# A change to a kernel

A Trainium2 kernel in raw Bass. Each change is traced through the code before it is run; then its result is given, and at the end why.

## The inputs

From the reference program:

~~~python
kernel_name = 'mk_xattn_ffn_d1_seqx_r8_e41e6f'
_drawn_inputs = setup_inputs
def setup_inputs(seed: int=0):
    np.random.seed(seed)
    _w = jnp.asarray
    def _rec_inputs():
        import jax
        import jax.numpy as jnp
        _rk = jax.random.key(seed)
        x = 7.22e-05 + 1 * jax.random.normal(jax.random.fold_in(_rk, 1), (32, 64, 256), jnp.float32)
        _lenS = 64 - jax.random.randint(jax.random.fold_in(_rk, 7), (32,), 0, max(1, 64 // 4) + 1, jnp.int32)
        _lenS2 = 64 - jax.random.randint(jax.random.fold_in(_rk, 8), (32,), 0, max(1, 64 // 4) + 1, jnp.int32)
        _ctx_2048P = jax.random.normal(jax.random.fold_in(_rk, 11), (32, 16, 256), jnp.float32)
        _ctx_2048c = jax.random.dirichlet(jax.random.fold_in(_rk, 511), 0.3 * jnp.ones((16,), jnp.float32), (32, 64))
        _ctx_2048t = jnp.einsum('bsk,bkd->bsd', _ctx_2048c, _ctx_2048P)
        _ctx_2048t = _ctx_2048t * jax.lax.rsqrt(jnp.mean(jnp.square(_ctx_2048t)) + 1e-12) * 0.953939
        ctx_2048 = 4.13588e-05 + 0.999923 * (_ctx_2048t + 0.3 * jax.random.normal(jax.random.fold_in(_rk, 611), (32, 64, 256), jnp.float32))
        return (x, ctx_2048)
    x, ctx_2048 = _rec_inputs()
    def _L0_xattn_setup():
        import jax, jax.numpy as jnp
        import numpy as np
        N_HEAD = 8
        key = jax.random.key(seed)
        k1, k2, k3 = jax.random.split(key, 3)
        b, d, m = (4, 128, 256)
        c, n = (128, 256)
        q = jax.random.normal(k1, (b, d, m), dtype=jnp.float32)
        k = jax.random.normal(k2, (d // d * b, d, n), dtype=jnp.float32).reshape(b, d, n)
        v = jax.random.normal(k3, (b, c, n), dtype=jnp.float32)
        return {'q': q, 'k': k, 'v': v}
    _L0_xattn_all = _L0_xattn_setup()
    _L0_xattn_in = {k: v for k, v in _L0_xattn_all.items() if k in ()}
    del _L0_xattn_all
    def _L0_ffn_setup():
        import jax, jax.numpy as jnp
        import numpy as np
        NUM_EXPERTS = 8
        TOP_K = 2
        EMB = 256
        MLP = 512
        B, S = (4, 128)
        key = jax.random.key(seed)
        ks = jax.random.split(key, 5)
        scale_x = 1.0
        return {'x': jax.random.normal(ks[0], (B, S, EMB), dtype=jnp.float32), 'gate_kernel': jax.random.normal(ks[1], (EMB, NUM_EXPERTS), dtype=jnp.float32) / np.sqrt(EMB), 'w0_kernel': jax.random.normal(ks[2], (NUM_EXPERTS, EMB, MLP), dtype=jnp.float32) / np.sqrt(EMB), 'w1_kernel': jax.random.normal(ks[3], (NUM_EXPERTS, EMB, MLP), dtype=jnp.float32) / np.sqrt(EMB), 'wo_kernel': jax.random.normal(ks[4], (NUM_EXPERTS, MLP, EMB), dtype=jnp.float32) / np.sqrt(MLP)}
    _L0_ffn_all = _L0_ffn_setup()
    _L0_ffn_in = {k: v for k, v in _L0_ffn_all.items() if k in ('gate_kernel', 'w0_kernel', 'w1_kernel', 'wo_kernel')}
    del _L0_ffn_all
    return {'x': x, 'ctx_2048': ctx_2048, 'L0_ffn_gate_kernel': _L0_ffn_in['gate_kernel'], 'L0_ffn_w0_kernel': _L0_ffn_in['w0_kernel'], 'L0_ffn_w1_kernel': _L0_ffn_in['w1_kernel'], 'L0_ffn_wo_kernel': _L0_ffn_in['wo_kernel']}
def setup_inputs(seed=0):
    import zlib
    import numpy as np
    out = dict(_drawn_inputs(seed))
    spreads = {}
    factors = {}
    for name, (base, spread) in spreads.items():
        noise = np.random.default_rng([zlib.crc32(name.encode()), seed]).standard_normal(out[name].shape)
        drawn = base * np.exp(spread * noise) if base else spread * noise
        out[name] = jnp.asarray(drawn.astype(out[name].dtype))
    for name, factor in factors.items():
        out[name] = (out[name] * factor).astype(out[name].dtype)
    return out
~~~

## The kernel

This version passes the check below. Parts that the changes do not touch are left out, as marked.

~~~python
import concourse.bass as bass
from concourse import mybir
from contextlib import ExitStack
def xattn_ffn_kernel(nc, x, ctx_in, gate_w, w0, w1, wo, out):
    f32 = mybir.dt.float32
    f16 = mybir.dt.float16
    bf16 = mybir.dt.bfloat16
    i32 = mybir.dt.int32
    u32 = mybir.dt.uint32
    ALU = mybir.AluOpType
    ACT = mybir.ActivationFunctionType
    AX = mybir.AxisListType
    P = 128
    B, S, M = x.shape
    HD = 8
    T = B * S // P
    ST = T // 2
# ... lines 18 to 23 left out
    KR = 2 * HR
    MXP = 2
    MXR = 2 * MXP
    MXSCALE = 2.0 ** 14
    LEAD = 10
    PTN = 8
    UNROLL = 6
    LOOPS = (T - 4) // UNROLL
    E, _, F = w0.shape
    TOPK = 2
    KC, FC = M // P, F // P
# ... lines 35 to 41 stand in the diff
            order.append(("max", 0))
        if p == 7:
            order.append(("max", 1))
# ... lines 45 to 49 left out
    pos = {k: n for n, k in enumerate(order)}
    ctx = ExitStack()
    with ctx:
        def sb(name, shape, dt=f32):
            return ctx.enter_context(nc.sbuf_tensor(name, shape, dt))
        def sem(name):
            return ctx.enter_context(nc.semaphore(name))
# ... lines 57 to 60 left out
        c_rows = ctx_in.rearrange("(t c) r m -> t (c r) m", c=2)
        q_stack = nc.dram_tensor("q_stack", [ST, 2, QPARTS, KPARTS, P // 2, 2, M], f16).ap()
        k_stack = nc.dram_tensor("k_stack", [ST, 2, KPARTS, P // 2, 2, M], bf16).ap()
# ... lines 64 to 75 stand in the diff
        v_sb = sb("v_sb", [P, 2, M])
        ident = sb("ident", [P, P])
        identh = sb("identh", [P, P], f16)
# ... lines 79 to 83 left out
        res = sb("res", [P, 2, M])
        normed = sb("normed", [P, 2, M])
        qpart = sb("qpart", [P, QPARTS, 2, M], f16)
        kpart = sb("kpart", [P, KPARTS, 2, M], bf16)
        Q = [sb(f"Q{i}", [KR + MXR, PAIRS, M], f16) for i in range(3)]
        K = [sb(f"K{i}", [KR + MXR, 2, PAIRS, M], bf16) for i in range(3)]
        mx = sb("mx", [P, 2, 2, 2, 4])
        mp = sb("mp", [P, 2, 2, 2, MXP, 4], f16)
        mrow = sb("mrow", [MXR * 4, 2, M], f16)
        vT = [sb(f"vT{i}", [P, 2, G, HD + 1]) for i in range(3)]
        pt = sb("pt", [P, PTN, 2, M])
        pvs = sb("pvs", [P, 4, 2, M])
# ... lines 96 to 104 stand in the diff
        iota_e = sb("iota_e", [P, E])
        iota_s = sb("iota_s", [P, P], f16)
# ... lines 107 to 113 stand in the diff
        gap = sb("gap", [P, T])
        e2 = sb("e2", [P, T])
# ... lines 116 to 123 stand in the diff
        base = sb("base", [P, E])
# ... lines 125 to 131 stand in the diff
        empty = sb("empty", [P, NT])
        row_of = sb("row_of", [P, NT])
        wlow = sb("wlow", [P, NT])
# ... lines 135 to 140 stand in the diff
        n_oh = TOPK * T * NT
        onehot_t = rest[:, 0:n_oh].rearrange("p (k t i) -> p k t i", k=TOPK, t=T)
# ... lines 143 to 151 stand in the diff
        pv_ps = [ctx.enter_context(nc.psum_tensor(f"pv_ps{i}", [P, 2, M], f32)) for i in range(2)]
        q_in = [sem(f"q_in{i}") for i in range(2)]
# ... lines 154 to 157 left out
        fills = sem("fills")
# ... lines 159 to 166 left out
        k_split = sem("k_split")
# ... lines 168 to 181 left out
        rd_out = sem("rd_out")
        num_in = sem("num_in")
# ... lines 184 to 190 stand in the diff
        ln2_done = sem("ln2_done")
        row_out = sem("row_out")
        turned = sem("turned")
# ... lines 194 to 211 left out
        xT_done = sem("xT_done")
        h0_full = sem("h0_full")
# ... lines 214 to 221 stand in the diff
        copied = sem("copied")
        block = ctx.enter_context(nc.Block())
        class Step:
            def __init__(self, i, c):
                self.i, self.c = i, c
                self.t = i * UNROLL + c
                self.s = i * (UNROLL // 2) + c // 2
                self.half1 = self.s + 1
                self.third = i * (UNROLL // 3) + c // 3
                self.par, self.k = c % 2, c % 3
                self.peeled = isinstance(i, int)
            def at(self, d):
                return Step(self.i, self.c + d)
# ... lines 235 to 251 left out
        def cols(a, t, n=1):
            return a[:, bass.ds(t, n), :]
        def flat(a):
            return a.rearrange("p u m -> p (u m)")
        class Slots:
# ... lines 257 to 260 left out
            def at(self, d):
                return Slots(self.i, self.c + d)
            def has(self, d):
                return not self.peeled or 0 <= self.t + d < NT
        def first_of(s):
            return isinstance(s, int)
# ... lines 267 to 279 left out
        def _(sp):
            def load_heads(dst, view, done):
                for t in range(2):
                    for h in range(2):
                        sp.dma_start(dst[64 * h:64 * h + 64, t, :], view[t, h]).then_inc(done[0], 16)
# ... lines 285 to 290 left out
            def store_stack(s):
                sp.wait_ge(k_split, s + 1)
# ... lines 293 to 297 left out
                for h in range(2):
                    half = slice(64 * h, 64 * h + 64)
                    for a in range(QPARTS):
                        sp.dma_start(q_stack[bass.ds(s, 1), h, a].rearrange("o k p u m -> p (o k) (u m)"),
                                     qpart[half, a:a + 1].rearrange("p k u m -> p k (u m)")
                                     .broadcast_to([64, KPARTS, 2 * M])).then_inc(stack_out, 16)
            def load_qk(st):
                sp.wait_ge(stack_out, (st.s + 1) * 96)
                q = q_stack[bass.ds(st.s, 1)].rearrange("o h a b (d p) u m -> (o h a b d) p u m", d=HD)
                sp.dma_start(Q[st.k][0:KR, :, :], q[:, :, st.par, :]).then_inc(qk_in[st.k], 16)
                for h in range(2):
                    k = k_stack[bass.ds(st.s, 1), h].rearrange("o b (d p) u m -> o (b d) p u m", d=HD)
                    for a in range(QPARTS):
                        r = HR * h + HR // 2 * a
                        sp.dma_start(K[st.k][r:r + HR // 2, h, :, :],
                                     k[0, :, :, st.par, :]).then_inc(qk_in[st.k], 16)
            def load_max(st, i, at):
                sp.wait_ge(ring_read, at + 1)
                sp.dma_start(Q[st.k][KR:KR + MXR, 4 * i:4 * i + 4, :], mrow[:, i, :]).then_inc(mrow_in[i], 16)
            def load_v(st):
                sp.dma_start(v_sb[:, st.par, :], c_rows[bass.ds(st.t, 1)].rearrange("o p m -> (o p) m")).then_inc(
# ... lines 319 to 328 left out
            def load_num(s, first):
                if not first:
                    sp.wait_ge(x2_done, s)
                for u in range(2):
                    sp.dma_start(num[:, u, :], acc[bass.ds(s, 1), G * u:G * u + G, 0:HD, :]
                                 .rearrange("o g r m -> (o g) r m")).then_inc(num_in, 16)
                sp.dma_start(xn[:, :, :], x_rows[bass.ds(s, 1)].rearrange("o p u m -> (o p) u m")).then_inc(num_in, 16)
            def scale_hop(s):
                sp.wait_ge(rd_done, s + 1)
                sp.dma_start(rden[bass.ds(s, 1)].rearrange("o g (c m) -> (o g c) m", c=4),
                             rd[:, :]).then_inc(rd_out, 16)
                sp.wait_ge(rd_out, (s + 1) * 16)
# ... lines 341 to 351 stand in the diff
            store_stack(0)
# ... lines 353 to 358 stand in the diff
            load_v(Step(0, 1))
            load_max(Step(0, 0), 0, 0)
            load_max(Step(0, 0), 1, 1)
            def step(st):
                sp.wait_ge(ring_full, ring(st, ("exp", 0)))
                sp.sem_inc(sp_waited, 1)
# ... lines 365 to 370 stand in the diff
                    load_max(st.at(1), 0, ring(st, ("max", 0)))
                if st.past(1) and st.par == 0:
                    load_den(st.at(-2).s)
                    load_num(st.at(-2).s, not st.past(3))
                    scale_hop(st.at(-2).s)
                if st.par == 1 and st.past(1) and st.before(T - 4):
# ... lines 377 to 405 stand in the diff
        @block.gpsimd
        def _(g):
            g.memset(mhalf[:, :], -0.5).then_inc(pool_fill, 1)
            g.memset(ident[:, :], 0.0).then_inc(pool_fill, 1)
            g.memset(identh[:, :], 0.0).then_inc(pool_fill, 1)
            g.wait_ge(pool_fill, 3)
            for m in (ident, identh):
# ... lines 413 to 424 left out
            def split_k(s):
# ... lines 426 to 428 left out
                g.sem_inc(pool_waited, 1)
                g.tensor_tensor(res[:, :, :], k, kpart[:, 0], ALU.subtract).then_inc(k_chain, 1)
                g.wait_ge(k_chain, s * 3 + 2)
                g.sem_inc(pool_waited, 1)
                g.tensor_copy(kpart[:, 1], res[:, :, :]).then_inc(k_chain, 1)
                g.wait_ge(k_chain, s * 3 + 3)
                g.sem_inc(pool_waited, 1)
                g.tensor_tensor(kpart[:, 2], res[:, :, :], kpart[:, 1], ALU.subtract).then_inc(k_split, 1)
            def split_q(s):
                q = cols(q_sb, s * 2, 2)
                g.tensor_copy(qpart[:, 0], q).then_inc(q_chain, 1)
                g.wait_ge(q_chain, s + 1)
                g.sem_inc(pool_waited, 1)
                g.tensor_tensor(qpart[:, 1], q, qpart[:, 0], ALU.subtract).then_inc(q_split, 1)
            def residual(s):
                g.wait_ge(num_in, (s + 1) * 80)
                g.tensor_tensor(num[:, :, :], num[:, :, :], rb[:, :, :], ALU.mult).then_inc(prod_done, 1)
                g.wait_ge(prod_done, s + 1)
                g.tensor_tensor(cols(q_sb, s * 2, 2), num[:, :, :], xn[:, :, :], ALU.add).then_inc(x2_done, 1)
                g.wait_ge(x2_done, s + 1)
                g.dma_start(xacc_rows[bass.ds(s, 1)].rearrange("o p u m -> (o p) u m"),
                            cols(q_sb, s * 2, 2)).then_inc(x2_out, 16)
            def prepare(s):
# ... lines 452 to 477 left out
            def gather(sl):
# ... lines 479 to 481 left out
                g.sem_inc(pool_waited, 1)
                g.indirect_dma_start(gx[sl.par], None, xrow, bass.IndirectOffsetOnAxis(ap=gidx[sl.par][:, 0:1], axis=0)
                                     ).then_inc(gx_in[sl.par], 16)
            def scatter(sl):
                g.wait_ge(y_done, sl.t + 1)
                g.wait_ge(y_out, sl.t * 16)
                g.sem_inc(pool_waited, 1)
                g.indirect_dma_start(xacc, bass.IndirectOffsetOnAxis(ap=sidx[sl.par][:, 0:1], axis=0), y_sb[sl.par],
                                     None, compute_op=ALU.add).then_inc(y_out, 16)
            g.wait_ge(row_out, ST * 16)
            g.wait_ge(zero_out, 32)
            g.wait_ge(x2_out, ST * 16)
# ... lines 494 to 502 left out
        def _(a):
            def evac_max(i, n, first):
                a.wait_ge(ring_full, n + 1)
                a.activation(mrow[:, i, :], ring_ps[i][0:MXR * 4, 0, 0:M // 2].bitcast(f16),
                             ACT.Copy).then_inc(ring_read, 1)
            def evac_v(k, j, par, n):
                a.wait_ge(ring_full, n + 1)
                a.activation(vT[k][:, j, :, 0:HD], ring_ps[par][:, 0, 0:P].rearrange("p (g d) -> p g d", d=HD),
                             ACT.Copy).then_inc(ring_read, 1)
            def exp(st, e):
# ... lines 513 to 515 left out
                a.activation(pt[:, e % PTN, :, :], bank(st, ("exp", e))[:, :, :],
                             ACT.Exp, scale=SCALE).then_inc(ring_read, 1)
            def evac_pv(st, b):
                a.wait_ge(pv_full, st.t * 4 + (2 * b + 2))
# ... lines 520 to 525 stand in the diff
            evac_v(0, 0, 0, 2)
            evac_v(0, 1, 1, 3)
            def step(st):
                for what, e in order:
                    if what == "exp":
                        exp(st, e)
                        if e == 3 and st.past(1):
# ... lines 533 to 538 stand in the diff
                            a.wait_ge(mrow_in[e], (st.t + 1) * 16)
                            evac_max(e, n, False)
                        else:
                            evac_v((st.k + 1) % 3, e, pos[(what, e)] % 2, n)
            run_steps(a, step)
# ... lines 544 to 550 stand in the diff
            a.wait_ge(gap_done, ST)
            a.activation(e2[:, :], gap[:, :], ACT.Exp).then_inc(e2_done, 1)
            def evac_x(sl):
# ... lines 554 to 574 stand in the diff
        @block.vector
        def _(v):
# ... lines 577 to 580 left out
            for b in range(2):
                v.memset(pv_ps[b][:, :, :], 0.0).then_inc(dve_fill, 1)
# ... lines 583 to 586 left out
            v.wait_ge(dve_fill, 14)
            for k in range(3):
# ... lines 589 to 594 stand in the diff
                n = b - a
                v.wait_ge(q_in[done], before)
                for t in range(a, b):
                    v.bn_stats(stats[:, t, :], q_sb[:, t, :]).then_inc(ln, 1)
# ... lines 599 to 603 left out
            def ln1_apply(a, b, done):
                v.wait_ge(rstd_done, done + 1)
                for t in range(a, b):
                    last = v.tensor_scalar(q_sb[:, t, :], q_sb[:, t, :], mv[:, t, 0:1], rstd[:, t:t + 1],
                                           ALU.subtract, ALU.mult)
                last.then_inc(qn_done, 1)
# ... lines 610 to 612 left out
            v.tensor_copy(qpart[:, 0], q_sb[:, 0:2, :]).then_inc(q_chain, 1)
            v.wait_ge(q_chain, 1)
            v.tensor_tensor(qpart[:, 1], q_sb[:, 0:2, :], qpart[:, 0], ALU.subtract).then_inc(q_split, 1)
            ln1(2, T, 1, 256)
            ln1_apply(2, T, 1)
            def reduce(n, par, i, j):
                v.wait_ge(max_full, n + 1)
                v.tensor_reduce(mx[:, i, :, :, j], max_ps[par][:, :, :, :], axis=AX.X, op=ALU.max).then_inc(max_read, 1)
            def parts(u, i, n, at):
                v.wait_ge(max_read, n + 1)
                if at is not None:
                    v.wait_ge(ring_full, at + 1)
                v.tensor_scalar(mp[:, i, :, :, 0, :], mx[:, i, :, :, :], -1.0 / MXSCALE, None,
                                ALU.mult).then_inc(mp_chain, 1)
# ... lines 627 to 632 stand in the diff
                    v.wait_ge(rd_out, s * 16)
                v.reciprocal(rd[:, :], den[:, :]).then_inc(rd_done, 1)
# ... lines 635 to 638 left out
            def step(st):
                for p in range(PAIRS):
                    if st.before(T - 2) or (st.before(T - 1) and p + LEAD < 2 * PAIRS):
                        n = st.t * PAIRS + (p + LEAD)
                        reduce(n, p % 2, ((p + LEAD) // 4) % 2, (p + LEAD) % 4)
                        if p % 4 == 1:
                            i = p // 4
                            at = ring(st.at(-1), ("max", i)) if st.past(1) else i
# ... lines 647 to 652 stand in the diff
                v.wait_ge(x2_done, s + 1)
                for u in range(2):
                    v.bn_stats(stats[:, u, :], q_sb[:, bass.ds(s * 2 + u, 1), :].rearrange("p o m -> p (o m)")).then_inc(
                        ln2, 1)
                v.wait_ge(ln2, s * 4 + 2)
                v.sem_inc(dve_waited, 1)
                for u in range(2):
                    v.bn_aggr(mv[:, u, :], stats[:, u, :]).then_inc(ln2, 1)
                v.wait_ge(ln2, s * 4 + 4)
# ... lines 662 to 672 stand in the diff
                    v.max(top[:, u, :], pv_ps[0][:, u, 0:E]).then_inc(top_chain, 1)
                v.wait_ge(top_chain, s * 4 + 2)
                v.tensor_tensor(gap[:, bass.ds(s * 2, 2)], top[:, :, 1], top[:, :, 0], ALU.subtract).then_inc(gap_done, 1)
                for u in range(2):
                    v.max_index(topi[:, u, :], top[:, u, :], pv_ps[0][:, u, 0:E]).then_inc(top_chain, 1)
                v.wait_ge(top_chain, s * 4 + 4)
                v.tensor_copy(chosen[:, :, bass.ds(s * 2, 2)],
                              topi[:, :, 0:TOPK].rearrange("p u k -> p k u")).then_inc(top_done, 1)
# ... lines 681 to 687 left out
            v.wait_ge(top_done, ST)
# ... lines 689 to 702 left out
            v.tensor_copy(rowcount[:, :], scan[src][:, lead + T - 1, :]).then_inc(count_done, 1)
# ... lines 704 to 726 left out
            then(v.tensor_tensor(scan[src][:, lead - 1:lead + T - 1, :], scan[src][:, lead - 1:lead + T - 1, :],
                                 base[:, None, :].broadcast_to([P, T, E]), ALU.add))
            for k in range(TOPK):
                then(v.tensor_tensor(A[:, k], A[:, k], scan[src][:, lead - 1:lead + T - 1, :], ALU.mult))
                then(v.tensor_reduce(slot[:, k, :], A[:, k], axis=AX.X, op=ALU.add))
# ... lines 732 to 736 left out
            then(v.tensor_scalar(wts[:, 0, :], norm[:, :], WSCALE, None, ALU.mult))
            then(v.tensor_tensor(wts[:, 1, :], wts[:, 0, :], e2[:, :], ALU.mult))
            for k in range(TOPK):
# ... lines 740 to 746 stand in the diff
                                     iota_t[:, None, :].broadcast_to([P, T, NT]), ALU.is_equal))
            for c in range(PAY):
                for k in range(TOPK):
                    then(v.tensor_tensor(told[:, c, k], onehot_t[:, k],
                                         pay[:, c, k, :, None].broadcast_to([P, T, NT]), ALU.mult))
            for k in range(TOPK):
# ... lines 753 to 756 left out
            told_ps = pv_ps[0].rearrange("p u m -> p (u m)")[:, 0:PAY * NT].rearrange("p (c i) -> p c i", c=PAY)
# ... lines 758 to 761 left out
            then(v.tensor_scalar(empty[:, :], tok[:, :], 0.0, dump[:, 0:1], ALU.is_equal, ALU.mult))
            then(v.scalar_tensor_tensor(row_of[:, :], tok[:, :], -1.0, empty[:, :], op0=ALU.add, op1=ALU.add))
            v.tensor_copy(tiles_i[0:1, 0:1], tiles_i[0:1, 0:1]).then_inc(slots_done, 1)
            def next_gather(sl):
                if sl.has(-2):
                    v.wait_ge(gx_in[sl.par], (sl.upto - 1) * 16)
                v.tensor_copy(gidx[sl.par][:, :], tok[:, bass.ds(sl.t, 1)]).then_inc(gidx_done, 1)
            next_gather(Slots(0, 0))
            next_gather(Slots(0, 1))
            def experts(sl):
                if sl.has(2):
                    next_gather(sl.at(2))
                if sl.has(0):
# ... lines 775 to 782 stand in the diff
                    if sl.has(-3):
                        v.wait_ge(y_out, (done.t - 1) * 16)
                    v.tensor_copy(sidx[done.par][:, :], row_of[:, bass.ds(done.t, 1)])
                    v.tensor_scalar(y_sb[done.par], pv_ps[done.par][:, 0, :], wslot[:, bass.ds(done.t, 1)], None,
                                    ALU.mult).then_inc(y_done, 1)
            run_slots(v, experts)
        @block.tensor
        def _(pe):
            def scores_max(n, st, p, par, first=False):
# ... lines 792 to 795 left out
                for mt in range(2):
                    for h in range(2):
                        last = nc.tensor.matmul(max_ps[par][:, mt, h, :], lhsT=Q[st.k][0:KR, p, mt * P:(mt + 1) * P],
                                                rhs=K[st.k][0:KR, h, p, :], start=True, stop=True)
                last.then_inc(max_full, 1)
# ... lines 801 to 803 left out
            def turn_max(u, i, n, first=False):
                free_ring(n, first)
                pe.wait_ge(mp_done, u + 1)
                for mt in range(2):
                    last = nc.tensor.transpose(ring_ps[i][0:MXR * 4, 0, 64 * mt:64 * mt + 64].bitcast(f16),
                                               mp[:, i, mt].rearrange("p h r j -> p (h r j)"), identh[:, :])
                last.then_inc(ring_full, 1)
            def turn_v(st, j, par, n):
                free_ring(n)
                if j == 0:
                    pe.wait_ge(v_in[st.par], st.half1 * 16)
                nc.tensor.transpose(ring_ps[par][:, 0, 0:P], v_sb[:, st.par, j * P:(j + 1) * P],
                                    ident[:, :]).then_inc(ring_full, 1)
            def scores_exp(st, e):
# ... lines 818 to 821 left out
                for nt in range(2):
                    last = nc.tensor.matmul(bank(st, ("exp", e))[:, nt, :],
                                            lhsT=K[st.k][0:KR + MXR, h, p, nt * P:(nt + 1) * P],
                                            rhs=Q[st.k][:, p, :], start=True, stop=True)
                last.then_inc(ring_full, 1)
            def pv(st, q):
# ... lines 828 to 830 left out
                for nt in range(2):
                    for j in range(4):
                        last = nc.tensor.matmul(pv_ps[q // 2][32 * j:32 * j + HD + 1, q % 2, :],
                                                lhsT=vT[st.k][:, nt, 4 * q + j, :], rhs=pt[:, (4 * q + j) % PTN, nt, :],
                                                start=(nt == 0), stop=(nt == 1))
                last.then_inc(pv_full, 1)
            pe.wait_ge(consts, 2)
            pe.wait_ge(fills, 1)
# ... lines 839 to 847 left out
            def step(st):
                for p in range(PAIRS):
                    if st.before(T - 2) or (st.before(T - 1) and p + LEAD < 2 * PAIRS):
                        scores_max(st.t * PAIRS + (p + LEAD), st.at((p + LEAD) // PAIRS), (p + LEAD) % PAIRS, p % 2)
                    if st.before(T - 1):
# ... lines 853 to 855 left out
                        if p == 5:
                            for j in range(2):
                                turn_v(st.at(1), j, place(st, ("vt", j)) % 2, ring(st, ("vt", j)))
# ... lines 859 to 862 left out
                    if p == 0 and st.past(1):
                        pv(st.at(-1), 3)
            run_steps(pe, step)
            pv(Step(0, T - 1), 3)
# ... lines 867 to 873 stand in the diff
                    for k in range(KC):
                        last = nc.tensor.transpose(max_ps[0][:, 0, u, k * P:(k + 1) * P],
                                                   normed[:, u, k * P:(k + 1) * P], ident[:, :])
                last.then_inc(turned, 1)
                pe.wait_ge(gT_done, s + 1)
                if not first_of(s):
                    pe.wait_ge(top_done, s)
                for u in range(2):
                    for k in range(KC):
                        last = nc.tensor.matmul(pv_ps[0][:, u, 0:E], lhsT=gT[:, 2 * u + k, :], rhs=gate_sb[:, k, :],
                                                start=(k == 0), stop=(k == KC - 1))
                last.then_inc(logits_full, 1)
# ... lines 886 to 891 left out
            pe.wait_ge(top_done, ST)
            for k in range(TOPK):
                for t in range(T):
                    n = k * T + t
                    pe.wait_ge(told_done, n + 1)
                    last = nc.tensor.matmul(pv_ps[0].rearrange("p u m -> p (u m)")[:, 0:PAY * NT]
                                            .rearrange("p (c i) -> p c i", c=PAY),
                                            lhsT=onehot_s[:, k, t, :], rhs=told[:, :, k, t, :],
                                            start=(n == 0), stop=(n == TOPK * T - 1))
            last.then_inc(slots_full, 1)
            def turn_x(sl):
# ... lines 903 to 950 stand in the diff
                    output(sl.at(-1))
                if sl.has(1):
                    turn_x(sl.at(1))
# ... lines 954 to 971 left out
~~~

## The check

Each version is built for the chip and then run in the instruction-level simulator with its race detector on. The run must end, and the outputs must be finite and agree with the reference within bounds. A version can fail by a data race, a semaphore race, a deadlock, NaN or inf, wrong values, a read of memory that it has not written, or a refusal by the build. The simulator fills memory that was never written with NaN and refuses most reads of bytes that still belong to an earlier tile. The race detector takes semaphore waits and drains, with what follows from them, as order. Queue order serves between TensorE's matmuls and transposes, except in the row-tile case below; on another engine it does not order a compute instruction's write after an earlier compute instruction's read, whatever the distance. It also counts as data races, when nothing orders them, two engines on one PSUM bank and 32-partition quadrant, reads included; two matmuls from different row tiles of one tiling mode into one bank and quadrant; and two Pool instructions in which different Q7 cores both read or both write the same 16 partitions, the cores being counted from each operand's start partition. A wait on an engine's compute instruction covers its earlier compute instructions. Most reads of SBUF or PSUM bytes last written under another tensor's name are refused, padding included.

## Change 1, to the kernel above

~~~diff
--- before.py
+++ after.py
@@ -35,7 +35,10 @@
     NT = B * S * TOPK // P + E - 1
     PAY = 3
     WSCALE = 2.0 ** 12
-    W_LOADS = 2 + LOOPS * UNROLL
+    XS, WS = 2.0 ** 6, 2.0 ** 8
+    UNITS = {1: (0, 1), 2: (2,), 3: (3, 4), 4: (5,), 5: (6,), 6: (7,)}
+    NUNIT = E * 2 // LOOPS
+    WO_HALF = E * FC // 2
     order = []
     for p in range(PAIRS):
         if p == 3:
@@ -64,12 +67,12 @@
         acc = nc.dram_tensor("acc", [ST, 2 * G, HD + 1, M], f32).ap()
         rden = nc.dram_tensor("rden", [ST, 2 * G, M], f32).ap()
         xacc = nc.dram_tensor("xacc", [B * S + P, M], f32).ap()
-        xrow = nc.dram_tensor("xrow", [B * S + 1, M], f32).ap()
+        xrow = nc.dram_tensor("xrow", [B * S + 1, 2 * M], f16).ap()
         xacc_rows = xacc[0:B * S].rearrange("(s u p) m -> s p u m", u=2, p=P)
         xrow_rows = xrow[1:B * S + 1].rearrange("(s u p) m -> s p u m", u=2, p=P)
         q_sb = sb("q_sb", [P, T, M])
-        w0_sb = sb("w0_sb", [P, E * KC, F])
-        w1_sb = sb("w1_sb", [P, E * KC, F])
+        w_sb = [sb(f"w{i}_sb", [P, E * KC, 2, F], f16) for i in range(2)]
+        w_raw = [sb(f"w_raw{i}", [P, KC, F]) for i in range(2)]
         wo_sb = sb("wo_sb", [P, E * FC, M])
         c_sb = wo_sb[:, 0:T, :]
         gate_sb = sb("gate_sb", [P, KC, E])
@@ -96,9 +99,9 @@
         den = sb("den", [P, 2 * M // HD])
         rd = sb("rd", [P, 2 * M // HD])
         rb = sb("rb", [P, 2, M])
+        zero = rb[:, 0]
         num = sb("num", [P, 2, M])
         xn = sb("xn", [P, 2, M])
-        zero = sb("zero", [P, M])
         mone = sb("mone", [P, T])
         tri = sb("tri", [P, P], f16)
         ones = sb("ones", [P, P], f16)
@@ -107,7 +110,6 @@
         iota_t = sb("iota_t", [P, NT], f16)
         token1 = sb("token1", [P, T], f16)
         dump = sb("dump", [P, 1])
-        gT = sb("gT", [P, 2 * KC, P])
         top = sb("top", [P, 2, E])
         topi = sb("topi", [P, 2, E], u32)
         chosen = sb("chosen", [P, TOPK, T])
@@ -116,8 +118,6 @@
         norm = sb("norm", [P, T])
         wts = sb("wts", [P, TOPK, T])
         pay = sb("pay", [P, PAY, TOPK, T], f16)
-        A = sb("A", [P, TOPK, T, E])
-        scan = [sb(f"scan{i}", [P, T // 2 + T, E]) for i in range(2)]
         rowcount = sb("rowcount", [P, E], f16)
         tiles_i = sb("tiles_i", [P, E], i32)
         ends = [sb(f"ends{i}", [P, E // 2 + E]) for i in range(2)]
@@ -125,7 +125,6 @@
         slot = sb("slot", [P, TOPK, T])
         slot_i = sb("slot_i", [P, 2, TOPK, T], i32)
         slot_f = sb("slot_f", [P, 2, TOPK, T])
-        past_end = sb("past_end", [P, NT, E])
         expert_f = sb("expert_f", [P, NT])
         expert_of = sb("expert_of", [P, NT], i32)
         tok = sb("tok", [P, NT])
@@ -135,6 +134,12 @@
         wslot = sb("wslot", [P, NT])
         gidx = [sb(f"gidx{i}", [P, 1], u32) for i in range(2)]
         sidx = [sb(f"sidx{i}", [P, 1], u32) for i in range(2)]
+        gT = q_sb[:, 0:2].rearrange("p u (k m) -> p (u k) m", m=P)
+        raw = [w.rearrange("p k f -> p (k f)") for w in w_raw]
+        A = raw[0][:, 0:TOPK * T * E].rearrange("p (k t e) -> p k t e", k=TOPK, t=T)
+        scan = [raw[1][:, i * 2 * T * E:i * 2 * T * E + (T // 2 + T) * E].rearrange("p (t e) -> p t e", e=E)
+                for i in range(2)]
+        past_end = raw[0][:, TOPK * T * E:TOPK * T * E + NT * E].rearrange("p (i e) -> p i e", e=E)
         half = pt[:, 0:PTN // 2].rearrange("p n u m -> p (n u m)")
         onehot_s = half.bitcast(f16).rearrange("p (k t s) -> p k t s", k=TOPK, t=T)
         rest = q_sb.rearrange("p t m -> p (t m)").bitcast(f16)
@@ -143,9 +148,8 @@
         told = rest[:, n_oh:(1 + PAY) * n_oh].rearrange("p (c k t i) -> p c k t i", c=PAY, k=TOPK, t=T)
         inter = [pt[:, i].rearrange("p u m -> p (u m)") for i in range(2)]
         sil = [pt[:, 2 + i].rearrange("p u m -> p (u m)") for i in range(2)]
-        interT = [pt[:, 4 + i].rearrange("p u m -> p (u m)") for i in range(2)]
-        xT = [pt[:, 6, i] for i in range(2)]
-        gx = [pt[:, 7, i] for i in range(2)]
+        xT = [pt[:, 6, i].bitcast(f16) for i in range(2)]
+        gx = [pt[:, 7, i].bitcast(f16) for i in range(2)]
         y_sb = [rb[:, i] for i in range(2)]
         max_ps = [ctx.enter_context(nc.psum_tensor(f"max_ps{i}", [P, 2, 2, M], f32)) for i in range(2)]
         ring_ps = [ctx.enter_context(nc.psum_tensor(f"ring_ps{i}", [P, 2, M], f32)) for i in range(2)]
@@ -184,7 +188,13 @@
         prod_done = sem("prod_done")
         x2_done = sem("x2_done")
         x2_out = sem("x2_out")
-        w_in = sem("w_in")
+        gate_in = sem("gate_in")
+        wo_in = sem("wo_in")
+        w_in = [sem(f"w_in{i}") for i in range(2)]
+        w_hi = sem("w_hi")
+        w_lo = sem("w_lo")
+        nhi_done = sem("nhi_done")
+        nparts_done = sem("nparts_done")
         sp_waited, pool_waited, dve_waited, pe_waited = (sem(n + "_waited") for n in ("sp", "pool", "dve", "pe"))
         zero_out = sem("zero_out")
         ln2 = sem("ln2")
@@ -214,8 +224,6 @@
         h1_full = sem("h1_full")
         sil_done = sem("sil_done")
         inter_done = sem("inter_done")
-        inter_turned = sem("inter_turned")
-        interT_done = sem("interT_done")
         y_full = sem("y_full")
         y_done = sem("y_done")
         y_out = sem("y_out")
@@ -341,11 +349,15 @@
                 for u in range(2):
                     sp.dma_start(rb[:, u, :], rden[bass.ds(s, 1), G * u:G * u + G]
                                  .rearrange("o g m -> (o g) m")[:, None, :].broadcast_to([G, HD, M])).then_inc(num_in, 16)
-            def load_w(dst, w, a, n):
-                sp.dma_start(dst[:, bass.ds(a, n), :], w[:, bass.ds(a, n), :]).then_inc(w_in, 16)
-            w0_view = w0.rearrange("e (k p) f -> p (e k) f", p=P)
-            w1_view = w1.rearrange("e (k p) f -> p (e k) f", p=P)
-            wo_view = wo.rearrange("e (k p) m -> p (e k) m", p=P)
+            def load_w(st, u):
+                sp.wait_ge(w_lo, st.i * NUNIT + (u + 1))
+                w = (w0, w1)[u % 2]
+                sp.dma_start(w_raw[u % 2][:, :, :], w[bass.ds(st.i * (NUNIT // 2) + u // 2, 1)]
+                             .rearrange("o (k p) f -> p (o k) f", p=P)).then_inc(w_in[u % 2], 16)
+            def load_wo(st, a, n):
+                chunk = st.i * -WO_HALF + (WO_HALF + a)
+                sp.dma_start(wo_sb[:, bass.ds(chunk, n), :],
+                             wo.rearrange("e (k p) m -> p (e k) m", p=P)[:, bass.ds(chunk, n), :]).then_inc(wo_in, 16)
             load_heads(q_sb, xq_view, q_in)
             load_heads(c_sb, ck_view, c_in)
             load_rest(q_sb, xq_view, q_in)
@@ -353,6 +365,9 @@
             sp.wait_ge(fills, 1)
             load_qk(Step(0, 0))
             load_rest(c_sb, ck_view, c_in)
+            sp.dma_start(gate_sb[:, :, :], gate_w.rearrange("(k p) e -> p k e", p=P)).then_inc(gate_in, 16)
+            sp.dma_start(xrow[0:1, :], zero.bitcast(f16)[0:1, :]).then_inc(zero_out, 16)
+            sp.dma_start(xacc[B * S:B * S + P, :], zero[:, :]).then_inc(zero_out, 16)
             load_qk(Step(0, 1))
             store_stack(1)
             load_v(Step(0, 0))
@@ -365,6 +380,9 @@
                 if st.before(T - 2):
                     load_qk(st.at(2))
                     load_v(st.at(2))
+                if not st.peeled:
+                    for u in UNITS[st.c]:
+                        load_w(st, u)
                 if st.past(1) and st.par == 0:
                     store_acc(st.at(-2).s)
                 if st.before(T - 1):
@@ -377,29 +395,19 @@
                     store_stack(st.at(3).s)
                 if st.before(T - 1):
                     load_max(st.at(1), 1, ring(st, ("max", 1)))
-                if not st.peeled:
-                    c, n = st.c - 1, E * KC // 2
-                    if c < 4:
-                        load_w((w0_sb, w1_sb)[c // 2], (w0_view, w1_view)[c // 2],
-                               st.i * n + c % 2 * (n // 2), n // 2)
-                    else:
-                        load_w(wo_sb, wo_view, E * FC // 2 + st.i * (E * FC // 4) + (c - 4) * (E * FC // 8), E * FC // 8)
-                elif st.c == T - 2:
-                    sp.wait_ge(k_split, ST)
-                    load_w(wo_sb, wo_view, 0, E * FC // 2)
-            sp.wait_ge(fills, 1)
-            sp.dma_start(gate_sb[:, :, :], gate_w.rearrange("(k p) e -> p k e", p=P)).then_inc(w_in, 16)
-            sp.dma_start(xrow[0:1, :], zero[0:1, :]).then_inc(zero_out, 16)
-            sp.dma_start(xacc[B * S:B * S + P, :], zero[:, :]).then_inc(zero_out, 16)
+                if not st.peeled and st.c >= 5:
+                    sp.wait_ge(k_split, st.i * (ST // 2) + ST // 2)
+                    load_wo(st, (st.c - 5) * (WO_HALF // 2), WO_HALF // 2)
+            sp.wait_ge(zero_out, 32)
             run_steps(sp, step)
             store_acc(ST - 1)
             load_den(ST - 1)
             load_num(ST - 1, False)
             scale_hop(ST - 1)
             with sp.Fori(0, ST) as s:
-                sp.wait_ge(ln2_done, s + 1)
+                sp.wait_ge(nparts_done, s + 1)
                 sp.dma_start(xrow_rows[bass.ds(s, 1)].rearrange("o p u m -> (o p) u m"),
-                             normed[:, :, :]).then_inc(row_out, 16)
+                             cols(q_sb, s * 2, 2).bitcast(f16)).then_inc(row_out, 16)
             sp.wait_ge(y_out, NT * 16)
             sp.dma_start(out.rearrange("b r m -> (b r) m"), xacc[0:B * S, :]).then_inc(copied, 16)
             sp.wait_ge(copied, 16)
@@ -520,6 +528,11 @@
                 if st.past(2) and st.par == 0 and b == 0:
                     a.wait_ge(acc_out, st.s * 64)
                 a.activation(pvs[:, 2 * st.par + b, :, :], pv_ps[b][:, :, :], ACT.Copy).then_inc(pv_read, 1)
+            def w_unit(st, u):
+                return w_sb[u % 2][:, bass.ds(st.i * (NUNIT // 2 * KC) + u // 2 * KC, KC)]
+            def split_hi(st, u):
+                a.wait_ge(w_in[u % 2], (st.i * (NUNIT // 2) + (u // 2 + 1)) * 16)
+                a.activation(w_unit(st, u)[:, :, 0, :], w_raw[u % 2][:, :, :], ACT.Copy, scale=WS).then_inc(w_hi, 1)
             a.wait_ge(fills, 1)
             evac_max(0, 0, True)
             evac_max(1, 1, True)
@@ -533,6 +546,8 @@
                             evac_pv(st.at(-1), 1)
                         if e == 11:
                             evac_pv(st, 0)
+                        if e in (7, 13) and not st.peeled and e // 7 < len(UNITS[st.c]) + (e == 7):
+                            split_hi(st, UNITS[st.c][e // 13])
                     elif st.before(T - 1):
                         n = ring(st, (what, e))
                         if what == "max":
@@ -544,7 +559,9 @@
             evac_pv(Step(0, T - 1), 1)
             def evac_rows(s):
                 a.wait_ge(turned, s + 1)
-                if not first_of(s):
+                if first_of(s):
+                    a.wait_ge(row_out, 16)
+                else:
                     a.wait_ge(logits_full, s)
                 a.activation(gT[:, :, :].rearrange("p k t -> p (k t)"), flat(max_ps[0][:, 0]), ACT.Copy).then_inc(gT_done, 1)
             all_pairs(a, evac_rows)
@@ -554,21 +571,15 @@
                 a.wait_ge(x_turned, sl.t + 1)
                 if sl.has(-2):
                     a.wait_ge(h1_full, sl.t - 1)
-                a.activation(xT[sl.par], ring_ps[1][:, 0, :], ACT.Copy).then_inc(xT_done, 1)
-            def evac_inter(sl):
-                a.wait_ge(inter_turned, sl.t + 1)
-                if sl.has(-2):
-                    a.wait_ge(y_full, sl.t - 1)
-                a.activation(interT[sl.par], flat(ring_ps[0]), ACT.Copy).then_inc(interT_done, 1)
+                a.activation(xT[sl.par], ring_ps[1][:, 0, :].bitcast(f16), ACT.Copy).then_inc(xT_done, 1)
             evac_x(Slots(0, 0))
             def experts(sl):
-                if sl.has(-1):
-                    evac_inter(sl.at(-1))
                 if sl.has(0):
                     a.wait_ge(h0_full, sl.t + 1)
                     if sl.has(-2):
                         a.wait_ge(inter_done, sl.t - 1)
-                    a.activation(sil[sl.par], flat(max_ps[sl.par][:, 0]), ACT.Silu).then_inc(sil_done, 1)
+                    a.activation(sil[sl.par], flat(max_ps[sl.par][:, 0]), ACT.Silu,
+                                 scale=1.0 / (XS * WS)).then_inc(sil_done, 1)
                 if sl.has(1):
                     evac_x(sl.at(1))
             run_slots(a, experts)
@@ -589,6 +600,7 @@
                 v.memset(K[k][KR:KR + MXP, 1, :, :], 0.0).then_inc(dve_fill, 1)
             v.wait_ge(dve_fill, 17)
             v.memset(zero[:, :], 0.0).then_inc(dve_fill, 1)
+            v.sem_inc(w_lo, 2)
             v.wait_ge(dve_fill, 18)
             v.memset(mx[:, :, :, :, :], 0.0).then_inc(fills, 1)
             def ln1(a, b, done, before):
@@ -627,6 +639,11 @@
                 v.wait_ge(mp_chain, u + 1)
                 v.scalar_tensor_tensor(mp[:, i, :, :, 1, :], mx[:, i, :, :, :], -1.0 / MXSCALE, mp[:, i, :, :, 0, :],
                                        op0=ALU.mult, op1=ALU.subtract).then_inc(mp_done, 1)
+            def split_lo(st, u):
+                w = w_sb[u % 2][:, bass.ds(st.i * (NUNIT // 2 * KC) + u // 2 * KC, KC)]
+                v.wait_ge(w_hi, st.i * NUNIT + (u + 1))
+                v.scalar_tensor_tensor(w[:, :, 1, :], w_raw[u % 2][:, :, :], WS, w[:, :, 0, :],
+                                       op0=ALU.mult, op1=ALU.subtract).then_inc(w_lo, 1)
             def recip(s, first):
                 v.wait_ge(den_in, (s + 1) * 16)
                 if not first:
@@ -647,6 +664,10 @@
                             parts(st.t * 2 + (2 + i), i, n, at)
                     if p == 5 and st.past(1) and st.par == 0:
                         recip(st.at(-2).s, not st.past(3))
+                    if not st.peeled and p == 5:
+                        split_lo(st, UNITS[st.c][0])
+                if not st.peeled and len(UNITS[st.c]) == 2:
+                    split_lo(st, UNITS[st.c][1])
             run_steps(v, step)
             recip(ST - 1, False)
             def normalise(s):
@@ -662,11 +683,18 @@
                 v.tensor_scalar(veps[:, 0:2], mv[:, 0:2, 1], EPS, None, ALU.add).then_inc(veps_done, 1)
                 v.wait_ge(rstd_done, s + 3)
                 if not first_of(s):
-                    v.wait_ge(row_out, s * 16)
+                    v.wait_ge(turned, s)
                 for u in range(2):
                     x2 = q_sb[:, bass.ds(s * 2 + u, 1), :].rearrange("p o m -> p (o m)")
                     last = v.tensor_scalar(normed[:, u, :], x2, mv[:, u, 0:1], rstd[:, u:u + 1], ALU.subtract, ALU.mult)
                 last.then_inc(ln2_done, 1)
+                nparts = cols(q_sb, s * 2, 2).bitcast(f16)
+                v.wait_ge(ln2_done, s + 1)
+                v.wait_ge(x2_out, (s + 1) * 16)
+                v.tensor_scalar(nparts[:, :, 0:M], normed[:, :, :], XS, None, ALU.mult).then_inc(nhi_done, 1)
+                v.wait_ge(nhi_done, s + 1)
+                v.scalar_tensor_tensor(nparts[:, :, M:2 * M], normed[:, :, :], XS, nparts[:, :, 0:M],
+                                       op0=ALU.mult, op1=ALU.subtract).then_inc(nparts_done, 1)
                 v.wait_ge(logits_full, s + 1)
                 v.sem_inc(dve_waited, 1)
                 for u in range(2):
@@ -740,7 +768,7 @@
                 then(v.tensor_copy(pay[:, 0, k, :], token1[:, :]))
             then(v.tensor_copy(pay[:, 1], wts[:, :, :]))
             then(v.tensor_tensor(pay[:, 2], wts[:, :, :], pay[:, 1], ALU.subtract))
-            v.wait_ge(x2_out, ST * 16)
+            v.wait_ge(row_out, ST * 16)
             v.wait_ge(pv_full, T * 4)
             for k in range(TOPK):
                 then(v.tensor_tensor(onehot_t[:, k], slot_f[:, 1, k, :, None].broadcast_to([P, T, NT]),
@@ -775,8 +803,9 @@
                     v.wait_ge(sil_done, sl.t + 1)
                     v.wait_ge(h1_full, sl.t + 1)
                     if sl.has(-2):
-                        v.wait_ge(inter_turned, sl.t - 1)
-                    v.tensor_tensor(inter[sl.par], sil[sl.par], flat(max_ps[sl.par][:, 1]), ALU.mult).then_inc(inter_done, 1)
+                        v.wait_ge(y_full, sl.t - 1)
+                    v.scalar_tensor_tensor(inter[sl.par], flat(max_ps[sl.par][:, 1]), 1.0 / (XS * WS), sil[sl.par],
+                                           op0=ALU.mult, op1=ALU.mult).then_inc(inter_done, 1)
                 if sl.has(-1):
                     done = sl.at(-1)
                     v.wait_ge(y_full, done.t + 1)
@@ -867,7 +896,7 @@
             pe.wait_ge(max_read, T * PAIRS)
             pe.wait_ge(pv_read, T * 2)
             pe.wait_ge(ring_read, RING0 + (T - 1) * RPT + G)
-            pe.wait_ge(w_in, W_LOADS * 16)
+            pe.wait_ge(gate_in, 16)
             def logits(s):
                 pe.wait_ge(ln2_done, s + 1)
                 for u in range(2):
@@ -903,48 +932,44 @@
                 pe.wait_ge(gx_in[sl.par], sl.upto * 16)
                 if sl.has(-1):
                     pe.wait_ge(xT_done, sl.t)
-                for k in range(KC):
-                    last = nc.tensor.transpose(ring_ps[1][:, 0, k * P:(k + 1) * P], gx[sl.par][:, k * P:(k + 1) * P],
-                                               ident[:, :])
+                for k in range(2 * KC):
+                    last = nc.tensor.transpose(ring_ps[1][:, 0, k * P // 2:(k + 1) * P // 2].bitcast(f16),
+                                               gx[sl.par][:, k * P:(k + 1) * P], identh[:, :])
                 last.then_inc(x_turned, 1)
-            def turn_inter(sl):
-                pe.wait_ge(inter_done, sl.t + 1)
-                if sl.has(-1):
-                    pe.wait_ge(interT_done, sl.t)
-                for k in range(FC):
-                    last = nc.tensor.transpose(flat(ring_ps[0])[:, k * P:(k + 1) * P], inter[sl.par][:, k * P:(k + 1) * P],
-                                               ident[:, :])
-                last.then_inc(inter_turned, 1)
             def expert(sl):
                 return pe.value_load(expert_of[0:1, bass.ds(sl.t, 1)], min_val=0, max_val=E - 1)
-            def weight(w, e, n, k):
-                return w[:, bass.ds(e * n + k, 1), :].rearrange("p o m -> p (o m)")
             def hidden(sl):
                 pe.wait_ge(xT_done, sl.t + 1)
                 if sl.has(-2):
                     pe.wait_ge(inter_done, sl.t - 1)
                 pe.sem_inc(pe_waited, 1)
                 e = expert(sl)
-                for w, bank_of, full in ((w0_sb, 0, h0_full), (w1_sb, 1, h1_full)):
-                    for k in range(KC):
-                        last = nc.tensor.matmul(flat(max_ps[sl.par][:, bank_of]), lhsT=xT[sl.par][:, k * P:(k + 1) * P],
-                                                rhs=weight(w, e, KC, k), start=(k == 0), stop=(k == KC - 1))
+                for i, full in ((0, h0_full), (1, h1_full)):
+                    for f in range(FC):
+                        for k in range(KC):
+                            w = w_sb[i][:, bass.ds(e * KC + k, 1), :, f * P:(f + 1) * P]
+                            for n, (wp, xp) in enumerate(((0, 0), (0, 1), (1, 0))):
+                                last = nc.tensor.matmul(flat(max_ps[sl.par][:, i])[:, f * P:(f + 1) * P],
+                                                        lhsT=w[:, :, wp].rearrange("p o f -> p (o f)"),
+                                                        rhs=xT[sl.par][:, (xp * KC + k) * P:(xp * KC + k + 1) * P],
+                                                        start=(k == 0 and n == 0), stop=(k == KC - 1 and n == 2))
                     last.then_inc(full, 1)
             def output(sl):
-                pe.wait_ge(interT_done, sl.t + 1)
+                pe.wait_ge(inter_done, sl.t + 1)
                 if sl.has(-2):
                     pe.wait_ge(y_done, sl.t - 1)
                 pe.sem_inc(pe_waited, 1)
                 e = expert(sl)
                 for k in range(FC):
-                    last = nc.tensor.matmul(pv_ps[sl.par][:, 0, :], lhsT=interT[sl.par][:, k * P:(k + 1) * P],
-                                            rhs=weight(wo_sb, e, FC, k), start=(k == 0), stop=(k == FC - 1))
+                    last = nc.tensor.matmul(pv_ps[sl.par][:, 0, :], lhsT=inter[sl.par][:, k * P:(k + 1) * P],
+                                            rhs=wo_sb[:, bass.ds(e * FC + k, 1), :].rearrange("p o m -> p (o m)"),
+                                            start=(k == 0), stop=(k == FC - 1))
                 last.then_inc(y_full, 1)
             pe.wait_ge(slots_done, 1)
+            pe.wait_ge(w_lo, 2 + 2 * E)
+            pe.wait_ge(wo_in, 2 * LOOPS * 16)
             turn_x(Slots(0, 0))
             def experts(sl):
-                if sl.has(-1):
-                    turn_inter(sl.at(-1))
                 if sl.has(0):
                     hidden(sl)
                 if sl.has(-1):
~~~

### Trace

1. Hunks in the diff's order.
- Constants: XS, WS, UNITS, NUNIT, WO_HALF replace W_LOADS.
- xrow becomes f16 [2049, 512]. w_sb is f16 hi/lo, and w_raw is two f32 staging tiles.
- zero becomes rb[:, 0], gT becomes q_sb[:, 0:2], and A, scan, past_end become views of w_raw.
- interT goes. xT and gx become f16 views of pt.
- Semaphores gate_in, wo_in, w_in[2], w_hi, w_lo, nhi_done, nparts_done are added; inter_turned and interT_done go.
- SP: load_w and load_wo per step, early gate and zero DMAs, row store from q_sb.
- ACT: split_hi, evac_rows wait on row_out, scaled Silu.
- DVE: sem_inc of w_lo, split_lo, nparts in normalise, row_out wait before onehot_t, new inter.
- PE: f16 turn_x, transposed hidden, output straight from inter, new waits.

2. Numbers: T=16, ST=8, LOOPS=2, E=8, KC=2, FC=4, NT=39, NUNIT=8, WO_HALF=16. Loop steps are t=1..6 and 7..12, with c=1..6.

3. Space. Added: w_raw 8192 bytes, with w_sb equal to the old w0+w1 (65536). Removed: zero 1024, gT 2048, A 1024, scan 1536, past_end 1248, together 6880. Growth is 1312 bytes. The printed tiles, taking G=16 and PAIRS=8: q_sb, w_sb, w_raw, wo 122880; through kpart 134976; Q and K 171840; through pvs 201152; through xn 207808; the rest near 211480. The left-out lines 79 to 83 hold small tiles such as stats, mv and rstd, perhaps 700 bytes. About 212200, plus some rounding, stands against about 208 KiB. It is tight, and no overflow is shown.

4. View sizes. raw[0] has 1024 floats: A 256 plus past_end 312 fit. raw[1]: scan at 0 and 256, each 192, fit. DVE writes A after its own split_lo reads; the later `v.wait_ge(ln2, s * 4 + 2)` waits on a later DVE instruction and so covers them. Who zeroes the lead rows of scan? Those lines are left out. An early fill would be overwritten by weights; a fill beside the scan would not. This stays open.

5. Weight ring. `v.sem_inc(w_lo, 2)` opens two units. load_w(u) waits `w_lo >= i*8+u+1`, so units up to u-2 are split. First trip: u=0 waits 1, u=1 waits 2, u=2 waits 3, which is split_lo(0). i=1, u=0 waits 9, meaning units 0..6 of i=0; u=1 waits 10, meaning unit 7. The last count is 2+16=18, equal to PE's `2 + 2 * E`. split_hi at c=1: e=7 gives 1<3, index 0; e=13 gives 1<2, index 1. At c=2, e=13 gives 1<1, false. w_in[parity] reaches 64 per loop trip, and each load follows the previous unit's split, so no two loads share it in flight.

6. Could this ring deadlock? At c=3, SP waits w_lo 5 for u=4, that is split_lo(2), at DVE step 2 p=5. That needs ACT's e=7 of step 2 and SP's load of unit 2 in step 2, both earlier. In even steps SP sits in scale_hop for rd_done; recip precedes split_lo at p=5, and load_w precedes scale_hop. DVE blocked at p=5 has already issued reduce(5) and parts. No cycle shows in the printed lines.

7. wo. For i=0 the chunks are 16 and 24, outside c_sb (chunks 0..15). For i=1 they are 0 and 8, after k_split 8. Four loads make 64 = `2 * LOOPS * 16`, a total wait. Pool's k_split instruction comes after its reads of c_sb.

8. zero as rb[:, 0]: memset, dve_fill 18, fills, SP wait, two DMAs. `sp.wait_ge(zero_out, 32)` precedes run_steps, hence the first rb load. The bitcast row is 512 f16 wide, matching xrow.

9. gT over q_sb[:, 0:2]: ACT writes after `a.wait_ge(row_out, 16)`. Could store 1 help meet that? Store 1 needs nparts_done 2, and DVE reaches it only after logits_full 1, which needs gT_done 1, which needs this wait. So only store 0 can meet it.

10. nparts overwrites q_sb columns in place. The bn_stats and normed reads are covered by `v.wait_ge(ln2_done, s + 1)`, and hi to lo by nhi_done. DVE's next write of normed follows ln2 waits on later DVE instructions and `turned`. The remaining reader is Pool's x2 store, a DMA from the same columns, covered only by `v.wait_ge(x2_out, (s + 1) * 16)`.

11. Does that count identify store s? In residual, Pool waits num_in, prod_done and x2_done, issues the DMA with `.then_inc(x2_out, 16)`, and returns. Residual(1) waits num_in 160, whose load waits x2_done 1, an engine semaphore of the tensor_tensor before the DMA. Nothing printed makes store 1 wait for store 0. DVE's normalise(0) waits x2_out 16 while stores 0, 1, 2 and on may all be in flight.

12. The Trainium skill's DMA page says that two DMAs in flight on one semaphore let a later one's engine increments fill an earlier one's count, and that nothing orders DMAs across the engines. So 16 can be met by parts of stores 0 and 1, and normalise(0) may overwrite columns that store 0 still reads. Before the change x2_out was awaited in the printed lines only at ST*16, a total, which is sound. Other printed partial waits have a serialising wait: scatter waits `y_out, sl.t * 16`, and SP waits rd_out itself. A wait in Pool's left-out step (lines 452 to 477) could serialise the stores; residual's own body is fully printed and has none.

13. Remaining places. turn_x: four f16 transposes fill 256 words of ring_ps[1], with input, identity and output all f16. hidden: lhsT w [128 k, 128 f], rhs xT [128 k, 128 tokens], output f by token. Each f group ends before the next start clears the bank's bits, so the data stays. output uses inter columns k*P as lhsT with wo chunk k, which is consistent. Scales: 2^6·2^8 are undone by 1/(XS*WS) on both h0 and h1. The inter op has one PSUM input, which the skill's PSUM page allows. inter reuse waits y_full t-1, xT waits h1_full t-1, max_ps waits inter_done t-1.

14. onehot_t over q_sb waits row_out 128, a total, and logits_full covers PE's gT reads.

15. Weighing. The open scan fill and the tight space rest on unseen lines. The x2_out partial wait is a visible defect on printed lines: different stores' increments can meet `(s + 1) * 16`. It is met in normalise(0), before routing. The forecast is a semaphore race, with the linked q_sb overwrite as the data-race reading, unless Pool's left-out step serialises the stores.

Verdict before the run: it fails with a semaphore race (chance of passing: 42 in 100).

### Result

The version failed with a semaphore race.

~~~text
SemaphoreRace: DVE (I-2851) waits for semaphore $139 x2_out >= 16, which can be met by Pool (I-911) (incremented it to 16) and also by Pool (I-1021) (incremented it to 128): on hardware the wait may pass after either.
~~~

## Trying a fix

Steps 11 and 12 found this. The DVE wait `x2_out >= 16` is that of `normalise(0)`; Pool's I-911 is the first store, and I-1021, at 128, the eighth. `residual` must let each store land before issuing the next, which also makes DVE's later partial counts exact.

~~~diff
--- before.py
+++ after.py
@@ -455,4 +455,5 @@
                 g.tensor_tensor(cols(q_sb, s * 2, 2), num[:, :, :], xn[:, :, :], ALU.add).then_inc(x2_done, 1)
                 g.wait_ge(x2_done, s + 1)
+                g.wait_ge(x2_out, s * 16)
                 g.dma_start(xacc_rows[bass.ds(s, 1)].rearrange("o p u m -> (o p) u m"),
                             cols(q_sb, s * 2, 2)).then_inc(x2_out, 16)
~~~

Store s is now issued only after s * 16 has arrived, so its increment is ordered after all those that `normalise(s - 1)` counts. The first wait is for 0 and passes at once; the DMA depends on nothing later, so no cycle appears, and no space is added. The remaining risk is a second fault that the race hid, above all the zero rows of `scan`, now in `w_raw`, whose fill is not printed. Chance of passing: 66 in 100.

The patched version passed the check.

The run confirms that holding store s for `x2_out` at `s * 16` clears the reported race and that no further fault showed; the patched version was not run on a chip. The patch cures the fault: each partial count in `normalise` can then come only from stores 0 to s. It gives up the overlap of one x2 store with the next, and Pool's later work queues behind the wait. The "must" before the run was too strict: a separate semaphore for each store would also keep one store's increments out of another's count. The forecast's risk about the fill of `scan` did not come true.

## Why change 1 failed

The deciding rule, from the Trainium skill's DMA page and the message, is that a partial count on a DMA semaphore does not prove that the earlier DMA has landed while a later one can add to it. Before the change the printed waits on `x2_out` were for `ST * 16`, a total that only all the stores together can meet. By the same page a chip could be harmed, since an early pass lets DVE overwrite columns still being stored to `xacc`. That corruption was not run, and needs a DMA engine that is still at its share of an earlier store when other engines have finished theirs of a later one.

The trace in hindsight. Steps 11 and 12 decided it and hold. Step 12 left a doubt on the unprinted part of Pool's step; the failing run settles it, as nothing there serialises the stores. Step 3's space sum, 212200 against about 208 KiB with about 700 bytes guessed, ends in a fit, which the build confirms. Step 4's question about the lead rows of `scan` rested on left-out lines; the failing run did not answer it, but the patched version passed with that part untouched, so the check finds no fault there.

To carry over. When a change adds a wait for part of a DMA semaphore's count, check each DMA on that semaphore that the wait does not count. Its increment must be ordered after the wait, or after the increments that the wait counts, for example by waiting for those before it is issued. A compute semaphore incremented before the DMA that the wait counts, as `x2_done` is here, does not give that.
